# A change to a kernel

A Trainium2 kernel in raw Bass. Each change is traced through the code before it is run; then its result is given, and at the end why.

## The inputs

The reference program's inputs, by name, type and shape:

~~~text
x: float32 [3125, 256]
src: int32 [53125]
dst: int32 [53125]
L0_gnn_w: float32 [1]
L0_gnn_W1: float32 [64, 256]
L0_gnn_W2: float32 [32, 64]
L0_gnn_W3: float32 [256, 32]
L0_mix_Wq: float32 [256, 256]
L0_mix_Wkv: float32 [512, 256]
L0_mix_Wproj: float32 [256, 256]
L0_mix_bproj: float32 [256]
L0_ffn_router_w: float32 [8, 256]
L0_ffn_w1: float32 [8, 256, 256]
L0_ffn_b1: float32 [8, 256]
L0_ffn_w2: float32 [8, 256, 256]
L0_ffn_b2: float32 [8, 256]
~~~

## The kernel

This version passes the check below. Parts that the changes do not touch are left out, as marked.

~~~python
from contextlib import ExitStack
import concourse.bass as bass
import concourse.mybir as mybir
from concourse.alu_op_type import AluOpType as ALU
F32, F16, BF16 = mybir.dt.float32, mybir.dt.float16, mybir.dt.bfloat16
F32R = mybir.dt.float32r
I32, U32 = mybir.dt.int32, mybir.dt.uint32
ACT = mybir.ActivationFunctionType
AX_X = mybir.AxisListType.X
N, D = 3125, 256
NE = 53125
TP = 125
NT = N // TP
J = 5
G = NT // J
EC = NE // TP
P = 128
H1, H2 = 64, 32
NX = 8
# ... lines 20 to 24 left out
ROW = D + 6
PART, WIDE = ROW, ROW + D
TOKEN, NEXT, W_LOW, W_HIGH, MEAN, SPAN = range(D, D + 6)
W = 5
NG = N // W
NB = NG // TP
GT = TP // W
CODE = 16384
# ... lines 33 to 42 stand in the diff
NCH = 2 * MC
CAP = 27 * TP
FRONT = 2 * TP
NULLS = MC - -(-N // P)
RR = NX * CAP + NULLS * P
NOWHERE = 65536.0
# ... lines 49 to 54 stand in the diff
    xs = nc.dram_tensor("xs", (RR + (P - TP) * NT, ROW), F32, kind="Internal").ap()
    xs_next = nc.dram_tensor("xs_next", (RR, WIDE), F32, kind="Internal").ap()
    with ExitStack() as ctx:
        def sb(name, shape, dt=F32):
            return ctx.enter_context(nc.sbuf_tensor(name, shape, dt))
        def sem(name):
            return ctx.enter_context(nc.semaphore(name))
        bank = [ctx.enter_context(nc.psum_tensor(f"bank{i}", [P, 512], F32)) for i in range(8)]
        agg = bank[0:3]
        lg_ps = bank[3]
        m0, m1, h0, h1 = bank[4:8]
        y0, y1, spare = bank[0:3]
        spread_ps, mix_ps = h0, h1
# ... lines 68 to 74 stand in the diff
                self.t, self.at, self.words = sb(name, [P, words]), 0, words
            def restart(self, at=0):
                self.at = at
                return self
            def take(self, rows, n, dt=F32):
                words = n if dt in (F32, I32) else (n + 1) // 2
                v = self.t[0:rows, self.at:self.at + words]
                self.at += words
                assert self.at <= self.words
                return v if dt == F32 else v.bitcast(dt)[:, 0:n]
        rows = sb("rows", [P, NT, ROW])
        xb = rows[0:TP, :, 0:D]
        r = Region("region_z", NT * H1 + NT * 3 * H1 // 2)
        z = r.take(TP, NT * H1).rearrange("p (t h) -> p t h", t=NT)
# ... lines 89 to 103 stand in the diff
        ek = r.take(TP, 2 * D).rearrange("p (s d) -> p s d", s=2)
        rk = r.take(TP, 2 * D).rearrange("p (s d) -> p s d", s=2)
        kb = r.take(TP, 2 * D).rearrange("p (s d) -> p s d", s=2)
        assert r.at <= adjT_at + NT * P
        r.restart(adjT_at - 2 - NT * P // 2)
        eq = r.take(P, 4 * TP).rearrange("p (s n) -> p s n", s=2)
        rq = r.take(P, 4 * TP).rearrange("p (s n) -> p s n", s=2)
        assert r.at <= adjT_at - 2
# ... lines 112 to 118 stand in the diff
        hT = r.take(P, 2 * D).rearrange("p (s d) -> p s d", s=2)
# ... lines 120 to 122 left out
        expert_f, prior, first_row = (r.take(1, 2 * MC).rearrange("p (r c) -> p r c", r=2) for _ in range(3))
# ... lines 124 to 127 left out
        spill_rows = r.take(TP, 3 * H1, BF16).rearrange("p (s h) -> p s h", s=3)
# ... lines 129 to 131 left out
        spill_rhs = r.take(TP, N + 1, BF16)[:, 0:N]
# ... lines 133 to 144 left out
        r = Region("region_c", 3 * WROW + 3 * D // 2 + 260)
        dst_rows = r.take(TP, NB * EC, I32).rearrange("p (b n) -> p b n", b=NB)
        value = r.take(TP, NB * P).rearrange("p (b n) -> p b n", b=NB)
        inside = r.take(TP, NB * P, F16).rearrange("p (b n) -> p b n", b=NB)
# ... lines 149 to 163 stand in the diff
        b2all = sb("b2all", [P, NX, D], BF16)
# ... lines 165 to 168 left out
        wident = sb("wident", [TP, TP])
# ... lines 170 to 180 left out
        before = sb("before", [TP, TP], BF16)
# ... lines 182 to 205 left out
        unheld = sb("unheld", [P, 1])
# ... lines 207 to 213 stand in the diff
        ksum_of = sb("ksum_of", [P, 2, NH])
# ... lines 215 to 225 left out
        first = sb("first", [TP, J, 2])
# ... lines 227 to 238 left out
        edges_in, z_in, gnn_in, q_in, kv_in, mix_in, ffn_in = map(sem, (
            "edges_in", "z_in", "gnn_in", "q_in", "kv_in", "mix_in", "ffn_in"))
        x_in = [sem(f"x_in{g}") for g in range(G)]
        pool_set, pool_step, iotas_set, eps_set, dve_step, act_step = map(sem, (
            "pool_set", "pool_step", "iotas_set", "eps_set", "dve_step", "act_step"))
        stats_done, std_done, shift_done, xn_done, xn_added, bp_added = map(sem, (
            "stats_done", "std_done", "shift_done", "xn_done", "xn_added", "bp_added"))
        t1_ready, t1_copied, zk_ready, z_copied, q_read, q_ready, k_read = map(sem, (
            "t1_ready", "t1_copied", "zk_ready", "z_copied", "q_read", "q_ready", "k_read"))
        k_done, qp_done, ctx_used, ctx_ready, ctx_copied, ksum_done, ctx_turned, ctx_back = map(sem, (
            "k_done", "qp_done", "ctx_used", "ctx_ready", "ctx_copied", "ksum_done", "ctx_turned", "ctx_back"))
        heads_ready, heads_masked, mout_ready, mout_done = map(sem, (
            "heads_ready", "heads_masked", "mout_ready", "mout_done"))
        zstep, zparts_done, ztab_stored = map(sem, ("zstep", "zparts_done", "ztab_stored"))
        codes_done, codes_stored, diag_done, first_ready, row_done, rows_landed, start_done = map(sem, (
            "codes_done", "codes_stored", "diag_done", "first_ready", "row_done", "rows_landed", "start_done"))
        wins_landed = [sem(f"wins_landed{b}") for b in range(NB)]
        rows_in = [sem(f"rows_in{b}") for b in range(NB)]
        value_done, held_done, held_ready, turned, keys_done, spill_known = map(sem, (
            "value_done", "held_done", "held_ready", "turned", "keys_done", "spill_known"))
# ... lines 259 to 264 stand in the diff
        spill_copied, spill_landed, spill_step, spill_ready, spill_summed = map(sem, (
            "spill_copied", "spill_landed", "spill_step", "spill_ready", "spill_summed"))
        h1_done, h1_dve, g2_ready, h2_act, h2_dve = map(sem, ("h1_done", "h1_dve", "g2_ready", "h2_act", "h2_dve"))
        w_in, b2_in, b2_step, b2_done, rows_set, null_set, nulls_stored = map(sem, (
            "w_in", "b2_in", "b2_step", "b2_done", "rows_set", "null_set", "nulls_stored"))
        g3_ready, x2_done, stats2_done, var2_done, std2_done, shift2_done, tk_done = map(sem, (
            "g3_ready", "x2_done", "stats2_done", "var2_done", "std2_done", "shift2_done", "tk_done"))
        t3_ready, tkT_done, lg_ready, lg_read, diff_done, ex_done, oh_done, pos_ready, pos_read = map(sem, (
            "t3_ready", "tkT_done", "lg_ready", "lg_read", "diff_done", "ex_done", "oh_done", "pos_ready", "pos_read"))
        slot_done, cum_done, table_done = map(sem, (
            "slot_done", "cum_done", "table_done"))
        span_done, top_done, slot_known = sem("span_done"), sem("top_done"), sem("slot_known")
        sent, landed, spare_rows = sem("sent"), sem("landed"), sem("spare_rows")
        xch_in = [sem(f"xch_in{s}") for s in range(XB)]
        added = [sem(f"added{s}") for s in range(XB)]
# ... lines 280 to 294 stand in the diff
            return sum(2 if hi - lo == J else 1 for lo, hi in ROUT[:g])
        def pos_from(lo, hi):
            return h1[0:TP, lo * 2 * NX:hi * 2 * NX]
        def h2_at(lo, hi, step=1):
# ... lines 299 to 309 stand in the diff
        @block.sync
        def _(sp):
            def load_x(g):
                tiles = a["x"].rearrange("(g t p) d -> g p t d", p=TP, g=G)[g]
                sp.dma_start(xb[0:112, g * J:(g + 1) * J, :], tiles[0:112]).then_inc(x_in[g], 16)
                sp.dma_start(xb[112:TP, g * J:(g + 1) * J, :], tiles[112:TP]).then_inc(x_in[g], 16)
            for g in range(3):
                load_x(g)
            sp.dma_start(src, a["src"].rearrange("(p c) -> p c", p=TP)).then_inc(edges_in, 16)
            sp.dma_start(dst[:], a["dst"].rearrange("(p c) -> p c", p=TP)).then_inc(edges_in, 16)
            for g in range(3, G):
                load_x(g)
            sp.dma_start(wself[:], a["w"].rearrange("(a b) -> a b", a=1).to_broadcast([TP, 1])).then_inc(gnn_in, 16)
            sp.dma_start(w2g[0:H1, :], a["W2T"]).then_inc(gnn_in, 16)
            sp.dma_start(w2g[H1:2 * H1, :], a["W2T"]).then_inc(gnn_in, 16)
            for q in range(3):
# ... lines 326 to 332 stand in the diff
            sp.wait_ge(null_set, 1)
            sp.dma_start(rows[TP:P, :, :], null[0:P - TP, 0:ROW].rearrange("p (a d) -> p a d", a=1).to_broadcast(
                [P - TP, NT, ROW])).then_inc(spare_rows, 16)
            for to, w in ((xs, ROW), (xs_next, WIDE)):
                sp.dma_start(to[NX * CAP:RR, :].rearrange("(b p) d -> p b d", p=P),
                             null[:, 0:w].rearrange("p (a d) -> p a d", a=1).to_broadcast([P, NULLS, w])
                             ).then_inc(nulls_stored, 16)
            sp.wait_ge(keys_done, 2)
            sp.wait_ge(codes_stored, 16)
# ... lines 342 to 345 left out
            sp.dma_start(w_all[:, :, 4 * D:WROW], a["b1T"].rearrange("p (e k) -> p e k", e=NX)).then_inc(w_in, 16)
            sp.wait_ge(b2_step, 5)
            sp.wait_ge(rows_set, 3)
            for s in range(3):
# ... lines 350 to 363 stand in the diff
                if c >= XB:
                    sp.wait_ge(added[c % XB], c // XB * 16)
                if c < MC:
                    sp.dma_start(xch[:, c % XB, 0:ROW], xs[bass.ds(at, P), :]).then_inc(xch_in[c % XB], 16)
                else:
                    sp.wait_ge(landed, sp.value_load(need_of[0:1, c - MC:c - MC + 1], min_val=1, max_val=MC))
                    sp.dma_start(xch[:, c % XB, :], xs_next[bass.ds(at, P), :]).then_inc(xch_in[c % XB], 16)
            sp.wait_ge(table_done, 1)
            sp.wait_ge(nulls_stored, (2 + 2 * NX) * 16)
            sp.wait_ge(sent, NT * 16)
            for c in range(NCH):
                load_chunk(c)
            for s in range(XB):
                sp.wait_ge(added[s], len(range(s, NCH, XB)) * 16)
        @block.gpsimd
        def _(pool):
# ... lines 380 to 412 left out
            nc.gpsimd.memset(adj[:, 0, :, TP:P], 0.0).then_inc(pad_zeroed, 1)
# ... lines 414 to 432 left out
            def keep(t):
                pool.wait_ge(xn_done, t + 1)
                nc.gpsimd.tensor_scalar(xb[:, t, :], xb[:, t, :], rstd1[:, t:t + 1], shift[:, t:t + 1], ALU.mult,
                                        ALU.add).then_inc(xn_added, 1)
            def split_z(g):
                here = slice(g * J, (g + 1) * J)
# ... lines 439 to 449 stand in the diff
                if t == 8:
# ... lines 451 to 539 left out
        @block.scalar
# ... lines 541 to 547 stand in the diff
            nc.scalar.activation(std[:, 0:J], mv[:, 0:J, 1], ACT.Sqrt, bias=epsc[:]).then_inc(std_done, 1)
            def copy_transposed(t):
                act.wait_ge(t1_ready, t + 1)
                if t >= 2:
                    act.wait_ge(q_ready, t - 1)
                nc.scalar.copy(xnT[:, t % 2, :, :], m0[:, 0:CB].rearrange("p (k n) -> p k n", k=2)
                               ).then_inc(t1_copied, 1)
            def read_projections(t):
                s = t % 2
                act.wait_ge(zk_ready, t + 1)
                nc.scalar.copy(z[:, t, :], (y0, y1)[s][0:TP, 0:H1]).then_inc(z_copied, 1)
# ... lines 559 to 561 left out
                nc.scalar.activation(rk[:, s, :], (y0, y1)[s][0:TP, H1:H1 + D], ACT.Relu).then_inc(k_read, 1)
                act.wait_ge(q_ready, t + 1)
                if t >= 2:
                    act.wait_ge(qp_done, t - 1)
                nc.scalar.activation(eq[:, s, :], (h0, h1)[s][:, 0:CB], ACT.Exp)
                nc.scalar.activation(rq[:, s, :], (h0, h1)[s][:, 0:CB], ACT.Relu).then_inc(q_read, 1)
            def store_chunks(n):
                t, i = divmod(n, NBLK)
                lo, hi = BLOCKS[i]
# ... lines 571 to 576 stand in the diff
                to = adj[:, t % 2, :, 0:TP].rearrange("p t (c u) -> p c t u", u=W)[:, lo:hi, :, :]
                nc.scalar.copy(to, count_bank(n)[:, 0:w * TP].rearrange("p (c t u) -> p c t u", c=w, t=NT)
# ... lines 579 to 590 left out
            for n in range(NBLK, NBLK * NT):
                if n == 2 * NBLK + 3:
                    act.wait_ge(mout_ready, 1)
# ... lines 594 to 608 stand in the diff
                if g >= 2:
# ... lines 610 to 615 left out
            def normalize_tokens(g):
                lo, hi = ROUT[g]
                act.wait_ge(shift2_done, g + 1)
                for j in range(hi - lo):
                    nc.scalar.activation(xb[:, lo + j, :], x2[:, g % 3, j, :], ACT.Identity,
                                         scale=rstd2[:, g % 2, j:j + 1], bias=shift2[:, g % 2, j:j + 1]).then_inc(tk_done, 1)
            def copy_tokens(g):
                n = ROUT[g][1] - ROUT[g][0]
                wide = min(n, 4) * TP
# ... lines 625 to 630 stand in the diff
                    act.wait_ge(t3_ready, turned_to(g + 1))
                    nc.scalar.copy(tkT[:, g % 2, :, 4 * TP:5 * TP], h0[:, 0:CB].rearrange("p (k n) -> p k n", k=2)
# ... lines 633 to 637 left out
            for g in range(NR):
# ... lines 639 to 648 stand in the diff
                act.wait_ge(xt_ready, c + 1)
# ... lines 650 to 675 left out
        def _(dve):
# ... lines 677 to 727 left out
            def find_rows():
# ... lines 729 to 731 left out
                first = setup_ps[0:TP, 0:TP].rearrange("p (a n) -> p a n", a=1).to_broadcast([TP, NB, TP])
# ... lines 733 to 763 left out
            def make_keys(second):
# ... lines 765 to 772 left out
                got = setup_ps[:, 0:n]
# ... lines 774 to 888 left out
            def mix_add(t):
                dve.wait_ge(mix_ready, t + 1)
                dve.wait_ge(bp_added, t + 1)
                nc.vector.tensor_tensor(xb[:, t, :], xb[:, t, :], mix_ps[0:TP, 0:D], ALU.add
                                        ).then_inc(mix_added, 1)
# ... lines 894 to 902 left out
            with dve.If(dve.value_load(spill[0:1, 0:1], min_val=0, max_val=1) > 0):
                dve.wait_ge(summed, NT)
                with dve.Fori(0, EC) as c:
# ... lines 906 to 911 left out
                    nc.vector.tensor_tensor(
                        spill_rhs.rearrange("p (t l) -> p t l", t=NT),
# ... lines 914 to 916 left out
                dve.wait_ge(spill_summed, EC)
# ... lines 918 to 932 stand in the diff
                lo, hi = ROUT[g]
# ... lines 934 to 950 stand in the diff
                    last = nc.vector.bn_aggr(rows[0:TP, lo + j, MEAN:SPAN + 1], stats2[:, g % 2, j, :])
                last.then_inc(var2_done, 1)
            def scale(g):
                lo, hi = ROUT[g]
                n = hi - lo
                dve.wait_ge(std2_done, g + 1)
                if g >= 2:
                    dve.wait_ge(tk_done, ROUT[g - 2][1])
# ... lines 959 to 961 left out
            def choose(g):
# ... lines 963 to 965 left out
                nc.vector.tensor_copy(lg[:, 0:n, :].rearrange("p j x -> p (j x)"), lg_ps[0:TP, 0:n * NX]
                                      ).then_inc(lg_read, 1)
                dve.wait_ge(lg_read, g + 1)
# ... lines 969 to 974 left out
                nc.vector.tensor_tensor(ex[:, 0:n], top[:, 0:n, 1], top[:, 0:n, 0], ALU.subtract).then_inc(diff_done, 1)
# ... lines 976 to 1078 left out
        def _(pe):
            def zero(ps, start):
                w = ps.shape[-1]
                return nc.tensor.matmul(ps, zeros[:, 0:ps.shape[0]], zeros[:, 0:w], start=start, stop=not start,
                                        skip_group_check=True)
            def keep_clock(ps, n):
                for _ in range(n):
                    nc.tensor.matmul(ps[:], ones16[:], zeros[:], start=True, stop=True)
# ... lines 1087 to 1172 left out
            zero(ctx_ps[0], False)
            zero(ctx_ps[1], False).then_inc(ctx_ready, 1)
            def add_up(t, i):
                if i == 0:
                    pe.wait_ge(turned_in[t % 2], (t // 2 + 1) * 16)
# ... lines 1178 to 1195 stand in the diff
                                            start=(c == 0), stop=(c == 1))
                return last
            def spread(t):
                pe.wait_ge(widened, t + 1)
                if t >= 1:
                    pe.wait_ge(qn_done, t)
# ... lines 1202 to 1207 left out
            def attend(t):
                pe.wait_ge(qn_done, t + 1)
                if t >= 1:
                    pe.wait_ge(mix_added, t)
# ... lines 1212 to 1220 left out
            for i in range(NBLK):
                count_chunks(NBLK + i)
                if i == 2:
                    pe.wait_ge(ctx_copied, 1)
                    for c in range(2):
                        for k in range(2):
                            at = (2 * c + k) * P
                            last = nc.tensor.transpose(mix_ps[:, at:at + P], keyed[:, c, k * P:(k + 1) * P], ident[:])
                    last.then_inc(ctx_turned, 1)
# ... lines 1230 to 1234 left out
            for c in range(2):
                for k in range(2):
                    e = H1 + D + c * P
                    last = nc.tensor.matmul(mix_ps[:, c * P:(c + 1) * P], wzkv[:, k, e:e + P],
# ... lines 1239 to 1250 stand in the diff
                        for c in range(2):
# ... lines 1252 to 1308 stand in the diff
                    pe.wait_ge(tk_done, lo + j + 1)
                    for k in range(2):
                        ps = (m0, m1)[k][:, j * TP:(j + 1) * TP] if j < 4 else h0[:, k * TP:(k + 1) * TP]
# ... lines 1312 to 1317 stand in the diff
                pe.wait_ge(tkT_done, copies_to(g + 1))
                if g == 0:
# ... lines 1320 to 1325 stand in the diff
                                                rw[:, k, :], start=(k == 0), stop=(k == 1))
                last.then_inc(lg_ready, 1)
            def positions(g):
                lo, hi = ROUT[g]
                n = 2 * NX
                pe.wait_ge(oh_done, g + 1)
                if g >= 1:
                    pe.wait_ge(pos_read, g)
                for t in range(lo, hi):
                    later = oh[:, t, :, :].rearrange("p (a r) x -> p a (r x)", a=1).to_broadcast([TP, NT - t, n])
                    nc.tensor.matmul(pos_from(t + 1, NT + 1).rearrange("p (j n) -> p j n", n=n),
                                     ones16[0:TP, 0:TP], later, start=False, stop=(t == NT - 1), skip_group_check=True)
# ... lines 1338 to 1362 stand in the diff
                if c >= 2:
# ... lines 1364 to 1424 left out
~~~

## The check

Each version is built for the chip and then run in the instruction-level simulator with its race detector on. The run must end, and the outputs must be finite and agree with the reference within bounds. A version can fail by a data race, a semaphore race, a deadlock, NaN or inf, wrong values, a read of memory that it has not written, or a refusal by the build. The simulator fills memory that was never written with NaN and refuses most reads of bytes that still belong to an earlier tile.

## Change 1, to the kernel above

~~~diff
--- before.py
+++ after.py
@@ -33,10 +33,14 @@
 KW = 126
 BLOCKS = [(0, 4), (4, 8), (8, 12), (12, 16), (16, 20), (20, 24), (24, 25)]
 NBLK = len(BLOCKS)
-HALF_TILES = 12
 MC = 31
-ROUT = [(0, 2), (2, 7), (7, 12), (12, 17), (17, 22), (22, 25)]
+ROUT = [(0, 3), (3, 8), (8, 13), (13, 17), (17, 22), (22, 25)]
 NR = len(ROUT)
+NOW = 17
+LATE = NT - NOW
+BLOCK = 4
+NOW_PAIRS = [((0, 4), (8, 12)), ((4, 8), (12, 16))]
+UNITS = 3 * NT
 BEHIND = 3
 EARLY_COUNTS = {21: (0,), 22: (1, 2), 23: (3, 4), 24: (5, 6)}
 XB = 8
@@ -49,6 +53,7 @@
 CTX0 = 128
 assert CAP >= FRONT + N and FRONT >= P and CAP % TP == 0
 assert NG == NB * TP and GT * W == TP and NE % TP == 0
+assert NOW == 4 * BLOCK + 1 and LATE == 2 * BLOCK and ROUT[3][1] == NOW
 def build(nc, a, out):
     ztab = nc.dram_tensor("ztab", (N, 3 * H1), BF16, kind="Internal").ap()
     codes = nc.dram_tensor("codes", (NE, 1), F32, kind="Internal").ap()
@@ -68,7 +73,6 @@
         ctx_ps = (lg_ps[:, CTX0:CTX0 + D + 1], spare[:, 0:D + 1])
         setup_ps = m1
         den_ps = h0[0:TP, CB:CB + NH]
-        by_token = [y0[0:TP, 0:D], y1[0:TP, 0:D], spare[0:TP, 0:D], y0[0:TP, D:2 * D], y1[0:TP, D:2 * D]]
         xt_ps, hid_ps, y_ps = (y0, y1), (m0, m1), (h0, h1)
         class Region:
             def __init__(self, name, words):
@@ -89,15 +93,32 @@
         zparts = r.take(TP, NT * 3 * H1, BF16).rearrange("p (t s h) -> p t s h", t=NT, s=3)
         r.restart()
         h2T = r.take(3 * H2, 2 * G * TP)
+        HOME = LATE * P // 2
+        def homes(region, at, n):
+            region.restart(at)
+            return [region.take(P, LATE * P, BF16).rearrange("p (t n) -> p t n", t=LATE) for _ in range(n)]
         r = Region("region_q", NT * 2 * TP)
         qp_all = r.take(P, NT * 2 * TP).rearrange("p (t n) -> p t n", t=NT)
+        homes_q = homes(r, 0, 11)
+        r = Region("region_p", 4 * D + 2 * (H1 + 2 * D))
+        wq = r.take(P, 2 * D).rearrange("p (k n) -> p k n", k=2)
+        wzkv = r.take(P, 2 * (H1 + 2 * D)).rearrange("p (k n) -> p k n", k=2)
+        wp_at = r.at
+        wp = r.take(P, 2 * D).rearrange("p (k n) -> p k n", k=2)
+        home_wq, *homes_wzkv = homes(r, 0, 3)
+        assert r.at <= wp_at
+        home_wp, = homes(r, wp_at, 1)
+        r = Region("region_r", HOME)
+        zr = r.take(TP, J * H1).rearrange("p (j h) -> p j h", j=J)
+        home_zr, = homes(r, 0, 1)
         r = Region("region_a", GT * (KW + P) + 2 * NT * P + 2)
         koh = r.take(P, 2 * GT * KW, BF16).rearrange("p (s c n) -> p s c n", s=2, c=GT)
         loh = r.take(P, 2 * GT * P, BF16).rearrange("p (s c n) -> p s c n", s=2, c=GT)
         adj = r.take(P, 2 * NT * P, BF16).rearrange("p (s t n) -> p s t n", s=2, t=NT)
         r.take(P, 2)
         adjT_at = r.at
-        adjT = r.take(P, 2 * NT * P, BF16).rearrange("p (s t n) -> p s t n", s=2, t=NT)
+        adjT = r.take(P, 2 * NOW * P, BF16).rearrange("p (s t n) -> p s t n", s=2, t=NOW)
+        homes_a = homes(r, r.at, 2)
         r.restart(adjT_at)
         xn = r.take(TP, 4 * (D + 1)).rearrange("p (s d) -> p s d", s=4)
         xnT = r.take(P, 4 * TP).rearrange("p (s k n) -> p s k n", s=2, k=2)
@@ -112,7 +133,7 @@
         r.restart()
         xch = r.take(P, XB * WIDE).rearrange("p (s d) -> p s d", s=XB)
         r.restart()
-        h1T = r.take(P, (HALF_TILES + 1) * TP)
+        h1T = r.take(P, (3 * BLOCK + 1) * TP)
         x2 = r.take(TP, 3 * J * D).rearrange("p (s j d) -> p s j d", s=3, j=J)
         tkT = r.take(P, 4 * J * TP).rearrange("p (s k n) -> p s k n", s=2, k=2)
         xT = r.take(P, 2 * D).rearrange("p (s d) -> p s d", s=2)
@@ -149,15 +170,15 @@
         keyf = r.take(P, NG)
         r.restart()
         keyed = r.take(P, 2 * D).rearrange("p (c d) -> p c d", c=2)
+        home_keyed, *homes_c = homes(r, 0, 7)
         r.restart()
         wc = r.take(P, 3 * WROW).rearrange("p (s f) -> p s f", s=3)
         b2c = r.take(P, 3 * D, BF16).rearrange("p (s f) -> p s f", s=3)
+        later = [*homes_c, home_wq, *homes_a, *homes_wzkv, home_wp, home_keyed, home_zr, *homes_q]
+        assert len(homes_c) == 6 and len(later) == NT
         dst = sb("dst", [TP, EC], I32)
         tile_of = sb("tile_of", [TP, EC])
         local = sb("local", [TP, EC])
-        wq = sb("wq", [P, 2, D])
-        wzkv = sb("wzkv", [P, 2, H1 + 2 * D])
-        wp = sb("wp", [P, 2, D])
         w2g = sb("w2g", [2 * H1, H2])
         w3g = sb("w3g", [3 * H2, D])
         rw = sb("rw", [P, 2, NX])
@@ -207,7 +228,6 @@
         spill = sb("spill", [P, 1], I32)
         keys = sb("keys", [P, NG, 2], BF16)
         locs = sb("locs", [P, NG, 2], BF16)
-        zr = sb("zr", [TP, J, H1])
         mout = sb("mout", [P, 2, D])
         mctx = sb("mctx", [P, 2, P])
         ksum = sb("ksum", [P, 2])
@@ -259,6 +279,7 @@
         pad_zeroed, wident_done, koh_done, loh_done, chunk_ready, adj_done = map(sem, (
             "pad_zeroed", "wident_done", "koh_done", "loh_done", "chunk_ready", "adj_done"))
         turned_in = [sem(f"turned_in{s}") for s in range(2)]
+        late_in = [sem(f"late_in{s}") for s in range(2)]
         summed, agg_ready = map(sem, ("summed", "agg_ready"))
         den_ready, den_inv, widened, den_spread, qn_done, mix_ready, mix_added = map(sem, (
             "den_ready", "den_inv", "widened", "den_spread", "qn_done", "mix_ready", "mix_added"))
@@ -280,15 +301,36 @@
         xt_ready, xT_done, w_copied, hid_ready, gelu_done, y_ready, ys_done = map(sem, (
             "xt_ready", "xT_done", "w_copied", "hid_ready", "gelu_done", "y_ready", "ys_done"))
         passed, restored, below_done = sem("passed"), sem("restored"), sem("below_done")
+        def half_of(tile):
+            return tile // (2 * BLOCK) if tile < NOW - 1 else 0 if tile < NOW else (tile - NOW) // BLOCK
         def column(tile):
-            return (tile % HALF_TILES) * TP if tile < 2 * HALF_TILES else HALF_TILES * TP
+            if tile < NOW - 1:
+                return tile % (2 * BLOCK) * TP
+            return 3 * BLOCK * TP if tile < NOW else (2 * BLOCK + (tile - NOW) % BLOCK) * TP
         def rows_of(tile):
-            half = tile // HALF_TILES if tile < 2 * HALF_TILES else 0
-            return half * H1, (half + 1) * H1
+            return half_of(tile) * H1, (half_of(tile) + 1) * H1
+        def sum_out(tile, n):
+            first, end = rows_of(tile)
+            if tile == NOW - 1:
+                return lg_ps[first:end, 0:n * TP]
+            at = column(tile) % (BLOCK * TP)
+            return agg[column(tile) // (BLOCK * TP)][first:end, at:at + n * TP]
+        def extra_of(g):
+            lo, hi = ROUT[g]
+            return hi - 1 if (hi - lo) % 2 else hi
         def quad_of(tile):
             g = [lo <= tile < hi for lo, hi in ROUT].index(True)
-            j = tile - ROUT[g][0]
-            return slice(j % 3 * H2, (j % 3 + 1) * H2), max(2 * g - 1, 0) + j // 3
+            lo = ROUT[g][0]
+            slot = sum((end - start) // 2 for start, end in ROUT[:g])
+            q, at = (2, slot) if tile == extra_of(g) else ((tile - lo) % 2, slot + (tile - lo) // 2)
+            return slice(q * H2, (q + 1) * H2), at
+        def by_token(tile):
+            g = [lo <= tile < hi for lo, hi in ROUT].index(True)
+            lo = ROUT[g][0]
+            if tile == extra_of(g):
+                return lg_ps[0:TP, D:2 * D]
+            j = tile - lo
+            return (y0, y1)[j % 2][0:TP, j // 2 * D:(j // 2 + 1) * D]
         def copies_to(g):
             return sum(3 if hi - lo == J else 2 for lo, hi in ROUT[:g])
         def turned_to(g):
@@ -299,11 +341,6 @@
             return h2T.rearrange("p (s n) -> p s n", n=TP)[:, lo:hi:step, :]
         def ps_at(ps, lo, hi, step=1):
             return ps[:, 0:4 * TP].rearrange("p (s n) -> p s n", n=TP)[:, lo:hi:step, :]
-        def block_out(i):
-            if i == NBLK - 1:
-                return lg_ps[0:H1, 0:TP]
-            half = i // 3
-            return agg[i % 3][half * H1:(half + 1) * H1, 0:4 * TP]
         def count_bank(n):
             return m1 if n < NBLK else (m0, m1)[(n - NBLK) % 2]
         block = ctx.enter_context(nc.Block())
@@ -326,7 +363,7 @@
                 sp.dma_start(w3g[q * H2:(q + 1) * H2, :], a["W3T"]).then_inc(gnn_in, 16)
             sp.dma_start(b2own[:], a["b2"].rearrange("e (q f) -> (e q) f", f=NX * D // P)).then_inc(b2_in, 16)
             sp.dma_start(bp[:], a["bp"].rearrange("(a d) -> a d", a=1).to_broadcast([TP, D])).then_inc(mix_in, 16)
-            sp.dma_start(wp[:], a["WpT"].rearrange("(k p) h -> p k h", p=P)).then_inc(mix_in, 16)
+            sp.dma_start(wp, a["WpT"].rearrange("(k p) h -> p k h", p=P)).then_inc(mix_in, 16)
             sp.wait_ge(codes_done, 1)
             sp.dma_start(codes.rearrange("(p c) a -> p (c a)", p=TP), code).then_inc(codes_stored, 16)
             sp.dma_start(rw[:], a["rT"].rearrange("(k p) h -> p k h", p=P)).then_inc(ffn_in, 16)
@@ -350,14 +387,30 @@
                 sp.dma_start(b2all[s:s + 1, :, :].rearrange("a e d -> a (e d)"), b2part[:, s, :]).then_inc(b2_done, 16)
             sp.wait_ge(xn_done, NT)
             sp.wait_ge(ctx_used, NT)
+            def home_free(t):
+                if t == 6:
+                    sp.wait_ge(q_ready, NT)
+                elif t == 9:
+                    sp.wait_ge(heads_ready, 1)
+                elif t == 11:
+                    sp.wait_ge(mout_ready, 1)
+                elif t == 12:
+                    sp.wait_ge(ctx_turned, 1)
+                elif t == 13:
+                    sp.wait_ge(zparts_done, G)
+                elif t >= NT - len(homes_q):
+                    sp.wait_ge(qn_done, -(-(t - NT + len(homes_q) + 1) * HOME // (2 * TP)))
             for t in range(NT):
                 sp.wait_ge(adj_done, NBLK * (t + 1))
                 if t >= 2:
                     sp.wait_ge(summed, t - 1)
-                sp.dma_start_transpose(adjT[:, t % 2, :, :], adj[:, t % 2, :, :]).then_inc(turned_in[t % 2], 16)
-                if 2 <= t < 2 + 2 * NX:
-                    r2, e = divmod(t - 2, NX)
-                    to, w = ((xs, ROW), (xs_next, WIDE))[r2]
+                sp.dma_start_transpose(adjT[:, t % 2, :, :], adj[:, t % 2, 0:NOW, :]).then_inc(turned_in[t % 2], 16)
+                home_free(t)
+                if t >= 2:
+                    sp.wait_ge(late_in[t % 2], t // 2 * 16)
+                sp.dma_start_transpose(later[t], adj[:, t % 2, NOW:NT, :]).then_inc(late_in[t % 2], 16)
+            for to, w in ((xs, ROW), (xs_next, WIDE)):
+                for e in range(NX):
                     sp.dma_start(to[e * CAP + FRONT - P:e * CAP + FRONT, :], null[:, 0:w]).then_inc(nulls_stored, 16)
             def load_chunk(c):
                 at = sp.value_load(row_of[0:1, c:c + 1], min_val=0, max_val=RR - P)
@@ -439,11 +492,11 @@
                 pool.wait_ge(z_copied, (g + 1) * J)
                 nc.gpsimd.tensor_copy(zparts[:, here, 0, :], z[:, here, :]).then_inc(zstep, 1)
                 pool.wait_ge(zstep, g * 3 + 1)
-                nc.gpsimd.tensor_tensor(zr[:], z[:, here, :], zparts[:, here, 0, :], ALU.subtract).then_inc(zstep, 1)
+                nc.gpsimd.tensor_tensor(zr, z[:, here, :], zparts[:, here, 0, :], ALU.subtract).then_inc(zstep, 1)
                 pool.wait_ge(zstep, g * 3 + 2)
-                nc.gpsimd.tensor_copy(zparts[:, here, 1, :], zr[:]).then_inc(zstep, 1)
+                nc.gpsimd.tensor_copy(zparts[:, here, 1, :], zr).then_inc(zstep, 1)
                 pool.wait_ge(zstep, g * 3 + 3)
-                nc.gpsimd.tensor_tensor(zparts[:, here, 2, :], zr[:], zparts[:, here, 1, :],
+                nc.gpsimd.tensor_tensor(zparts[:, here, 2, :], zr, zparts[:, here, 1, :],
                                         ALU.subtract).then_inc(zparts_done, 1)
             for t in range(NT):
                 keep(t)
@@ -541,7 +594,7 @@
         def _(act):
             act.dma_start(wzkv[:, :, 0:H1], a["W1T"].rearrange("(k p) h -> p k h", p=P)).then_inc(z_in, 16)
             act.dma_start(wzkv[:, :, H1:H1 + 2 * D], a["WkvT"].rearrange("(k p) h -> p k h", p=P)).then_inc(kv_in, 16)
-            act.dma_start(wq[:], a["WqT"].rearrange("(k p) h -> p k h", p=P)).then_inc(q_in, 16)
+            act.dma_start(wq, a["WqT"].rearrange("(k p) h -> p k h", p=P)).then_inc(q_in, 16)
             act.wait_ge(eps_set, 1)
             nc.scalar.activation(warm[:], epsc[:], ACT.Sqrt)
             act.wait_ge(stats_done, 1)
@@ -571,6 +624,7 @@
                 act.wait_ge(chunk_ready, n + 1)
                 if t >= 2 and i == 0:
                     act.wait_ge(turned_in[t % 2], t // 2 * 16)
+                    act.wait_ge(late_in[t % 2], t // 2 * 16)
                 if t < 2 and i == 0:
                     act.wait_ge(pad_zeroed, t + 1)
                 w = hi - lo
@@ -594,15 +648,18 @@
                     nc.scalar.copy(mout[:].rearrange("p c d -> p (c d)"), mix_ps[:]).then_inc(mout_done, 1)
                 store_chunks(n)
             act.wait_ge(agg_ready, 1)
-            for j in range(2):
-                nc.scalar.activation(h1T[:, j * 4 * TP:(j + 1) * 4 * TP], agg[j][:, 0:4 * TP], ACT.Relu
-                                     ).then_inc(h1_done, 1)
+            nc.scalar.activation(h1T[:, 0:BLOCK * TP], agg[0][:, 0:BLOCK * TP], ACT.Relu).then_inc(h1_done, 1)
             act.wait_ge(g2_ready, 1)
             nc.scalar.activation(h2_at(0, 3)[0:64], ps_at(m0, 0, 3)[0:64], ACT.Relu)
-            nc.scalar.activation(h2_at(1, 2)[64:96], ps_at(m0, 1, 2)[64:96], ACT.Relu).then_inc(h2_act, 1)
-            act.wait_ge(g2_ready, 3)
-            nc.scalar.activation(h2_at(5, 9)[0:64], ps_at(h0, 0, 4)[0:64], ACT.Relu)
-            nc.scalar.activation(h2_at(5, 9, 2)[64:96], ps_at(h0, 0, 4, 2)[64:96], ACT.Relu).then_inc(h2_act, 1)
+            nc.scalar.activation(h2_at(0, 2)[64:96], ps_at(m0, 0, 2)[64:96], ACT.Relu).then_inc(h2_act, 1)
+            def late_first():
+                act.wait_ge(agg_ready, 2)
+                nc.scalar.activation(h1T[:, 2 * BLOCK * TP:3 * BLOCK * TP], agg[2][:, 0:BLOCK * TP], ACT.Relu
+                                     ).then_inc(h1_done, 1)
+            def late_second():
+                act.wait_ge(g2_ready, 3)
+                nc.scalar.activation(h2_at(7, 10)[0:64], ps_at(spare, 0, 3)[0:64], ACT.Relu)
+                nc.scalar.activation(h2_at(7, 10, 2)[64:96], ps_at(spare, 0, 3, 2)[64:96], ACT.Relu).then_inc(h2_act, 1)
             def token_scale(g):
                 lo, hi = ROUT[g]
                 act.wait_ge(var2_done, g + 1)
@@ -625,6 +682,9 @@
                 if g >= 2:
                     act.wait_ge(lg_ready, g - 1)
                 act.wait_ge(t3_ready, turned_to(g) + 1)
+                if g == 0:
+                    act.wait_ge(late_in[0], (NT + 1) // 2 * 16)
+                    act.wait_ge(late_in[1], NT // 2 * 16)
                 for k, ps in enumerate((m0, m1)):
                     nc.scalar.copy(tkT[:, g % 2, k, 0:wide], ps[:, 0:wide]).then_inc(tkT_done, 1)
                 if n == J:
@@ -639,10 +699,14 @@
                 n = ROUT[g][1] - ROUT[g][0]
                 if g + 1 < NR:
                     normalize_tokens(g + 1)
+                if g == 2:
+                    late_second()
                 act.wait_ge(diff_done, g + 1)
                 nc.scalar.activation(ex[:, 0:n], ex[:, 0:n], ACT.Exp).then_inc(ex_done, 1)
                 if g + 1 < NR:
                     copy_tokens(g + 1)
+                if g == 1:
+                    late_first()
                 if g + 2 < NR:
                     token_scale(g + 2)
             def copy_x(c):
@@ -918,15 +982,14 @@
             def relu(to, got):
                 return nc.vector.tensor_scalar(to, got, 0.0, None, ALU.max)
             dve.wait_ge(agg_ready, 1)
-            relu(h1T[:, 2 * 4 * TP:3 * 4 * TP], agg[2][:, 0:4 * TP])
-            relu(h1T[0:H1, 3 * 4 * TP:3 * 4 * TP + TP], lg_ps[0:H1, 0:TP]).then_inc(h1_dve, 1)
+            relu(h1T[:, BLOCK * TP:2 * BLOCK * TP], agg[1][:, 0:BLOCK * TP])
+            relu(h1T[0:H1, 3 * BLOCK * TP:3 * BLOCK * TP + TP], lg_ps[0:H1, 0:TP]).then_inc(h1_dve, 1)
             mix_add(NT - 1)
             dve.wait_ge(g2_ready, 2)
-            relu(h2_at(3, 5)[0:64], ps_at(m1, 0, 2)[0:64])
+            relu(h2_at(3, 6)[0:64], ps_at(m1, 0, 3)[0:64])
             relu(h2_at(3, 4)[64:96], ps_at(m1, 0, 1)[64:96])
-            relu(h2_at(9, 10)[64:96], ps_at(m1, 2, 3)[64:96]).then_inc(h2_dve, 1)
-            dve.wait_ge(g2_ready, 4)
-            relu(h2_at(9, 10)[0:64], ps_at(h1, 0, 1)[0:64]).then_inc(h2_dve, 1)
+            relu(h2_at(6, 7)[0:32], ps_at(m1, 3, 4)[0:32])
+            relu(h2_at(6, 7)[32:64], ps_at(h0, 0, 1)[32:64]).then_inc(h2_dve, 1)
             def chain(ins):
                 link(ins)
             def add_graph(g):
@@ -934,17 +997,23 @@
                 if g >= 3:
                     dve.wait_ge(tk_done, ROUT[g - 3][1])
                 dve.wait_ge(g3_ready, hi)
-                for j in range(min(3, hi - lo)):
-                    both = hi - lo > j + 3
-                    end = j + 4 if both else j + 1
-                    got = (y0, y1, spare)[j][0:TP, 0:(1 + both) * D].rearrange("p (j d) -> p j d", d=D)
-                    nc.vector.scalar_tensor_tensor(x2[:, g % 3, j:end:3, :], got, 0.0, xb[:, lo + j:lo + end:3, :],
-                                                   ALU.max, ALU.add).then_inc(x2_done, 1 + both)
                 known = lo
-                for t in sorted(range(lo, hi), key=lambda t: ((t - lo) % 3, t)):
-                    if t - lo < 3:
-                        known += 2 if t + 3 < hi else 1
-                        dve.wait_ge(x2_done, known)
+                order = []
+                for j in range(2):
+                    end = min(j + 4, extra_of(g) - lo)
+                    mine = list(range(lo + j, lo + end, 2))
+                    got = (y0, y1)[j][0:TP, 0:len(mine) * D].rearrange("p (j d) -> p j d", d=D)
+                    nc.vector.scalar_tensor_tensor(x2[:, g % 3, j:end:2, :], got, 0.0, xb[:, lo + j:lo + end:2, :],
+                                                   ALU.max, ALU.add).then_inc(x2_done, len(mine))
+                    known += len(mine)
+                    order += [(t, known) for t in mine]
+                if extra_of(g) < hi:
+                    t = extra_of(g)
+                    nc.vector.scalar_tensor_tensor(x2[:, g % 3, t - lo, :], by_token(t), 0.0, xb[:, t, :], ALU.max,
+                                                   ALU.add).then_inc(x2_done, 1)
+                    order.append((t, hi))
+                for t, known in order:
+                    dve.wait_ge(x2_done, known)
                     nc.vector.bn_stats(stats2[:, g % 2, t - lo, :], x2[:, g % 3, t - lo, :]).then_inc(stats2_done, 1)
                 dve.wait_ge(stats2_done, hi)
                 for j in range(hi - lo):
@@ -1178,18 +1247,21 @@
                 if t == 0 and i == 0:
                     pe.wait_ge(zparts_done, G)
                     pe.wait_ge(wident_done, 1)
-                last = None
                 for part in range(3):
-                    for b in ((i, i + 3) if i < 3 else (NBLK - 1,)):
-                        lo, hi = BLOCKS[b]
-                        last = nc.tensor.matmul(block_out(b), zparts[:, t, part, :], adjT[0:TP, t % 2, lo:hi, 0:TP],
-                                                start=False, stop=False, skip_group_check=True)
-                if i == 3:
-                    first, end = rows_of(t)
-                    to = agg[(t % HALF_TILES) // 4][first:end, (t % 4) * TP:(t % 4 + 1) * TP] if t < NT - 1 else \
-                        lg_ps[0:H1, 0:TP]
-                    last = nc.tensor.matmul(to, z[:, t, :], wident[:], start=False, stop=False, skip_group_check=True)
-                    last.then_inc(summed, 1)
+                    for lo, hi in (NOW_PAIRS[i] if i < 2 else [(NOW - 1, NOW)]):
+                        nc.tensor.matmul(sum_out(lo, hi - lo), zparts[:, t, part, :], adjT[0:TP, t % 2, lo:hi, 0:TP],
+                                         start=False, stop=False, skip_group_check=True)
+                if i == 2:
+                    nc.tensor.matmul(sum_out(t, 1), z[:, t, :], wident[:], start=False, stop=False,
+                                     skip_group_check=True).then_inc(summed, 1)
+            def add_later(first, end):
+                for t, part in (divmod(u, 3) for u in range(first, end)):
+                    if part == 0:
+                        pe.wait_ge(late_in[t % 2], (t // 2 + 1) * 16)
+                    for lo in (0, BLOCK):
+                        nc.tensor.matmul(sum_out(NOW + lo, BLOCK), zparts[:, t, part, :],
+                                         later[t][0:TP, lo:lo + BLOCK, 0:TP], start=False, stop=False,
+                                         skip_group_check=True)
             def denominators(t):
                 for c in range(2):
                     last = nc.tensor.matmul(den_ps[:, 0:NH], qp_all[:, t, c * TP:(c + 1) * TP], ksum_of[:, c, :],
@@ -1239,12 +1311,10 @@
                                             mout[:, c, k * P:(k + 1) * P], start=(k == 0), stop=(k == 1))
             last.then_inc(heads_ready, 1)
             spread(0)
-            for t in range(1, NT + 1):
+            for t in range(1, NT):
                 for i in range(NBLK):
                     if t + 1 < NT:
                         count_chunks(NBLK * (t + 1) + i)
-                    if i < 4:
-                        add_up(t - 1, i)
                     if t == 1 and i == 2:
                         pe.wait_ge(mix_in, 32)
                         pe.wait_ge(heads_masked, 1)
@@ -1252,57 +1322,71 @@
                             last = nc.tensor.matmul(mix_ps[:, c * D:(c + 1) * D], mctx[:, c, :], wp[:, c, :],
                                                     start=True, stop=True)
                         last.then_inc(mout_ready, 1)
-                    if t < NT and i == 4:
+                    if i == (4 if t == 1 else 0):
                         spread(t)
+                    if 2 <= i < 5:
+                        add_up(t - 1, i - 2)
                     if t == 1 and i == 6:
                         pe.wait_ge(mout_done, 1)
-                    if i == 6 and t < NT:
+                    if i == 6:
                         attend(t - 1)
+            add_later(0, 12)
+            for i in range(3):
+                add_up(NT - 1, i)
             with pe.If(pe.value_load(spill[0:1, 0:1], min_val=0, max_val=1) > 0):
                 with pe.Fori(0, EC) as c:
                     pe.wait_ge(spill_ready, c + 1)
                     for part in range(3):
-                        for b, (lo, hi) in enumerate(BLOCKS):
-                            last = nc.tensor.matmul(block_out(b), spill_rows[:, part, :], spill_rhs[:, lo * TP:hi * TP],
-                                                    start=False, stop=False, skip_group_check=True)
+                        for lo, hi in (*NOW_PAIRS[0], *NOW_PAIRS[1], (NOW - 1, NOW), (NOW, NOW + BLOCK), (NOW + BLOCK, NT)):
+                            last = nc.tensor.matmul(sum_out(lo, hi - lo), spill_rows[:, part, :],
+                                                    spill_rhs[:, lo * TP:hi * TP], start=False, stop=False,
+                                                    skip_group_check=True)
                     last.then_inc(spill_summed, 1)
-            for ps in agg:
-                zero(ps[:, 0:4 * TP], False)
+            for ps in agg[0:2]:
+                zero(ps[:, 0:BLOCK * TP], False)
             zero(lg_ps[:, 0:TP], False).then_inc(agg_ready, 1)
             attend(NT - 1)
+            add_later(12, 15)
             pe.wait_ge(adj_done, NBLK * NT)
-            keep_clock(m0, 3)
             def graph2(ps, tiles, first):
                 for t in tiles:
                     half, end = rows_of(t)
                     q, at = quad_of(t)
-                    to = 2 if t == NT - 1 else at - first
-                    last = nc.tensor.matmul(ps[q, to * TP:(to + 1) * TP], w2g[half:end, :],
+                    last = nc.tensor.matmul(ps[q, (at - first) * TP:(at - first + 1) * TP], w2g[half:end, :],
                                             h1T[half:end, column(t):column(t) + TP], start=True, stop=True)
-                last.then_inc(g2_ready, 1)
-            pe.wait_ge(h1_done, 2)
-            graph2(m0, range(0, 7), 0)
+                return last
+            pe.wait_ge(h1_done, 1)
             pe.wait_ge(h1_dve, 1)
-            graph2(m1, (7, 8, 9, 10, 11, 24), 3)
-            graph2(h0, range(12, 22), 5)
-            pe.wait_ge(mix_added, NT)
-            graph2(h1, range(22, 24), 9)
+            graph2(m0, range(0, 8), 0).then_inc(g2_ready, 1)
+            graph2(h0, range(16, 17), 6)
+            graph2(m1, range(8, 16), 3).then_inc(g2_ready, 1)
+            add_later(15, 18)
+            def graph2_late():
+                pe.wait_ge(h1_done, 2)
+                graph2(spare, range(NOW, NOW + BLOCK), 7)
+                zero(spare[:, BLOCK * TP:512], False)
+                graph2(spare, range(NOW + BLOCK, NT), 7).then_inc(g2_ready, 1)
             def graph3(g):
                 lo, hi = ROUT[g]
-                pe.wait_ge(h2_act, 1 if g < 3 else 2)
-                if g >= 2:
-                    pe.wait_ge(h2_dve, 1 if g < NR - 1 else 2)
+                if g < 2:
+                    pe.wait_ge(h2_act, 1)
+                elif g < 4:
+                    pe.wait_ge(h2_dve, 1)
+                else:
+                    pe.wait_ge(h2_act, 2)
                 if g >= 1:
                     pe.wait_ge(x2_done, lo)
                 for t in range(lo, hi):
+                    if t == extra_of(g) and g >= 2:
+                        pe.wait_ge(lg_read, g - 1)
                     q, at = quad_of(t)
-                    nc.tensor.matmul(by_token[t - lo], h2T[q, at * TP:(at + 1) * TP], w3g[q, :],
+                    nc.tensor.matmul(by_token(t), h2T[q, at * TP:(at + 1) * TP], w3g[q, :],
                                      start=True, stop=True).then_inc(g3_ready, 1)
-            def transpose_tokens(g):
+            def transpose_tokens(g, units):
                 lo, hi = ROUT[g]
                 if g == 0:
-                    pe.wait_ge(h2_act, 2)
-                    pe.wait_ge(h2_dve, 2)
+                    pe.wait_ge(h2_act, 1)
+                    pe.wait_ge(h2_dve, 1)
                 else:
                     pe.wait_ge(tkT_done, copies_to(g))
                 for j in range(hi - lo):
@@ -1312,6 +1396,8 @@
                         last = nc.tensor.transpose(ps, xb[:, lo + j, k * P:(k + 1) * P], ident[0:TP, 0:TP])
                     if j in (3, hi - lo - 1):
                         last.then_inc(t3_ready, 1)
+                    elif units:
+                        add_later(units + j, units + j + 1)
                     else:
                         nc.tensor.matmul(h0[:, P * 2:P * 4], ones16[:], zeros[:, 0:P * 2], start=True, stop=True)
             def logits(g):
@@ -1320,6 +1406,8 @@
                     pe.wait_ge(ffn_in, 16)
                 else:
                     pe.wait_ge(lg_read, g)
+                if g + 1 < NR:
+                    pe.wait_ge(x2_done, ROUT[g + 1][1])
                 for j in range(ROUT[g][1] - ROUT[g][0]):
                     for k in range(2):
                         last = nc.tensor.matmul(lg_ps[0:TP, j * NX:(j + 1) * NX], tkT[:, g % 2, k, j * TP:(j + 1) * TP],
@@ -1338,25 +1426,39 @@
                 nc.tensor.matmul(pos_from(lo, hi), before[:], oh[:, lo:hi].rearrange("p j r x -> p (j r x)"),
                                  start=False, stop=True, skip_group_check=True).then_inc(pos_ready, 1)
             graph3(0)
-            keep_clock(lg_ps, 7)
+            add_later(18, 24)
             graph3(1)
-            keep_clock(lg_ps, 7)
-            transpose_tokens(0)
+            add_later(24, 33)
+            transpose_tokens(0, 0)
             pe.wait_ge(cum_done, 1)
+            pe.wait_ge(mix_added, NT)
             nc.tensor.matmul(pos_from(0, NT + 1).rearrange("p (j n) -> p j n", n=2 * NX), ones16[0:TP, 0:TP],
                              cum[:].rearrange("p (a n) -> p a n", a=1).to_broadcast([TP, NT + 1, 2 * NX]),
                              start=True, stop=False, skip_group_check=True)
-            keep_clock(lg_ps, 4)
+            add_later(33, 39)
             logits(0)
-            for g in range(NR):
+            graph3(2)
+            add_later(39, 45)
+            transpose_tokens(1, 45)
+            positions(0)
+            add_later(48, 57)
+            logits(1)
+            graph3(3)
+            add_later(57, 63)
+            transpose_tokens(2, 63)
+            positions(1)
+            add_later(66, UNITS)
+            zero(spare[:, 0:BLOCK * TP], False).then_inc(agg_ready, 1)
+            logits(2)
+            graph2_late()
+            for g in range(2, NR):
+                if g + 1 < NR:
+                    transpose_tokens(g + 1, 0)
                 if g + 2 < NR:
                     graph3(g + 2)
-                if g + 1 < NR:
-                    transpose_tokens(g + 1)
                 positions(g)
                 if g + 1 < NR:
-                    pe.wait_ge(lg_read, g + 1)
-                    keep_clock(lg_ps, 3)
+                    keep_clock(spare, 3)
                     logits(g + 1)
             def turn_rows(c):
                 pe.wait_ge(xch_in[c % XB], (c // XB + 1) * 16)
~~~

### Trace

1. Hunks in order.
- Constants: `ROUT` becomes (0,3),(3,8),(8,13),(13,17),(17,22),(22,25); `NOW`=17, `LATE`=8, `BLOCK`=4, `UNITS`=75.
- Regions: eleven homes in region_q, four in the new region_p, one in region_r, two in region_a, seven in region_c; `adjT` shrinks to 17 tiles.
- `wq`, `wzkv`, `wp`, `zr` become views. `late_in[2]` is new.
- Layout: `column`, `rows_of`, `sum_out`, `extra_of`, `quad_of`, `by_token` replace the old layout and `block_out`.
- SP: two transposes per tile, `home_free`, null stores moved behind the loop.
- ACT: a second slot wait, `late_first`, `late_second`, a `late_in` wait before `tkT`.
- DVE: new relu pieces and a new `add_graph`.
- PE: `add_up`, `add_later`, `graph2_late`, `graph3`, `logits` waits, `spread` at i=0.

2. Region arithmetic. `HOME` = 8*128/2 = 512 words. region_p: wq 0..512, wzkv 512..1600, wp 1600..2112; three homes end at 1536 and home_wp ends at 2112. region_q: 11*512 = 5632 of 6250. region_a: 3150+3200+3200+2 = 9552, `adjT` 2176 more gives 11728, two homes end at 12752, exactly 25*254+6400+2. region_c needs 3584; 3*WROW is at least 3072, plus 384+260 = 3716. The list has 6+1+2+2+1+1+1+11 = 25 homes. The growth is 352 words, small.

3. Is each home free when SP fills it? t=0..5 lie above `keyed`, over setup data; SP has waited `keys_done` 2 and `ctx_used` NT. t=6 is wq, behind `q_ready` NT. t=7,8 lie over projection scratch, behind `ctx_used`. t=9,10 are wzkv, whose last printed reader increments `heads_ready`. t=11 is wp, behind `mout_ready`. t=12 is keyed, behind `ctx_turned`. t=13 is zr, behind `zparts_done` G. t=14 waits `qn_done` ceil(512/250)=3; t=24 waits ceil(5632/250)=23. Whether the normalised q is stored apart from `qp_all` is in left-out lines.

4. Does SP block the count loop? ACT storing tile 24 waits `late_in[0]` 192, so tile 22's late copy, which needs `qn_done` ceil(9*512/250)=19. PE issued `spread(18)` long before. At t=23 the wait is 21, and `spread(20)` precedes it. No cycle appears there.

5. DMA counts. SP waits `late_in[t % 2]` at t//2*16 before the next on that semaphore, so one is in flight each. `turned_in` is protected by `summed` t-1. Both transposes issue from SP, one stream. Within regions each destination offset is a multiple of 32 bytes (38208, 46912, 6400, slot stride 4352); the base addresses are not printed.

6. PSUM of the sums. `sum_out(0,4)` is agg[0] rows 0:32, `sum_out(8,4)` agg[0] rows 32:64; 4 and 12 go to agg[1]; 16 to lg_ps; 17: column 1000, agg[2] rows 0:32; 21: rows 32:64. The self term of t=20 lands at 1375%500=375. All use K=125, so no row-tile clash. The units 0-12, 12-15, 15-18, 18-24, 24-33, 33-39, 39-45, 45-48, 48-57, 57-63, 63-66, 66-75 cover 75 once each.

7. Does `h2T` overwrite live `zparts`? h2T is words 0..1250 of region_z; zparts starts at 800, 48 words per tile. Slot 6 (750..875) covers tiles 0 and 1. DVE writes it after `g2_ready` 2, and `add_later(0, 12)` has already used tiles 0..3 in PE order. Slots 7..9 reach tile 9; `late_second` waits `g2_ready` 3, behind unit 74. This overlap is closed by those waits.

8. Does `tkT` hit `adj`? tkT is 5465..7965, adj begins at 6350. `copy_tokens(0)` waits `late_in[0]` 208 and `late_in[1]` 192, all 13 and 12 copies. x2 ends at 5465 and h1T at 1625, over koh and loh, whose readers precede `agg_ready` on PE.

9. Slots of graph2. Group bases are 0,1,3,5,7,9. m0 takes tiles 0..7: q0/q1 at 0,1,2, q2 at 0 (tile 2) and 1 (tile 7); ACT copies 0..3 and 0..2. m1 takes 8..15: q0 at 3..6, q1 at 3..5, q2 at 3; tile 16 is q1 at 6 in h0. DVE's four relus match. Spare: 17..24 give q0/q1 at 7,8,9 and q2 at 7 and 9; the step-2 copy matches.

10. Row tiles. The Trainium skill, page PSUM, says two different row tiles of one tiling mode writing one bank × quadrant at the same time collide. `graph2_late` writes both halves into spare; `zero(spare[:, BLOCK * TP:512], False)` is issued between with all rows. In graph3, q0 goes to y0, q1 to y1, q2 to lg_ps, one row tile per bank.

11. Engine against engine in lg_ps. Logits sit at columns below 40, the extra token at 256. graph3(2) waits `lg_read` 1, graph3(4) waits 3, graph3(5) waits 4; graph3(3) has no extra (`extra_of`=17). `logits(g)` waits `x2_done` ROUT[g+1][1]: 8, 13, 17, 22, 25, with graph3(g+1) issued earlier each time. graph3(1) waits x2_done 3.

12. Spare against ACT. `late_first` waits `agg_ready` 2; the next PE write of spare waits `h1_done` 2. `keep_clock(spare, 3)` follows graph3(4), which waits `h2_act` 2.

13. Is there a cycle through the late work? ACT at g=1 does exp, copy_tokens(2), then late_first. PE before agg_ready 2 needs oh_done 2 and tk_done 13, both earlier. At g=2, normalize_tokens(3) needs scale(3), fed by token_scale(3) and graph3(3); then late_second. PE transpose 3 needs tk_done 17, earlier on ACT. ACT runs normalize(g+1) before exp(g), which suggests that DVE finishes add_graph(g+1) before choose(g) completes, as the new logits wait wants; the DVE call order itself is left out.

14. `add_graph` for g=0: j=0 covers [0], j=1 [1], then tile 2; counts 1,2,3. g=1: [3,5],[4,6],7; counts 5,7,8. g=3: four tiles, 15,17. Slices and PSUM widths agree. h1 (mix_ps) is reused after `mix_added` NT.

15. One thinner place: `spill_rhs` scratch is ordered by `summed`, not by the late copy of tile 23. Its address is unprinted and its branch is conditional, so no finding follows. `spread` at i=0 relies on unprinted DVE order too.

16. Nothing printed yields a fault. The riskiest new access is h2T slot 6 over zparts tiles 0 and 1, closed by `add_later(0, 12)` ahead of `g2_ready`. The residue is a possible hang from hidden DVE order, or a race over hidden buffers. A pass is forecast.

Verdict before the run: it passes the check (chance of passing: 74 in 100).

### Result

The version failed with a data race.

~~~text
PsumBankConflict: PSUM bank conflict (core 0): PE WRITE(bank2) and the earlier PE WRITE(bank2) both use PSUM bank 2, partitions 0-31, and nothing orders them: the earlier instruction is PE instruction #1705 and engine PE is only synchronized with PE instructions through #1692. PSUM collision: two Tensor Engine matmuls from different row tiles (stationary operands at SBUF partitions 0 and 64, tiling mode 64x32) write the same PSUM bank quadrant (partitions 0-31 and 0-31) without ordering. The PE array runs different row tiles of one tiling mode concurrently; on trn2 this is NRT error 1004 (PSUM_COLLISION) at 4 or more fp32 columns per matmul and silently wrong sums at 1-2 columns.
Prior Instruction I-8838 :  PE Matmult out=[dt.float32@bank2_set+125:[[512, 32], [1, 125]]] in=[dt.float32@region_a_set+1250:[[12752, 64], [1, 125]], dt.float32@w2g_set:[[32, 64], [1, 32]]] start_tensor_calc=True stop_tensor_calc=True tile_size=(64, 32) tile_position=(0, 0) 
Current Instruction I-8842 :  PE Matmult out=[dt.float32@bank2_set+250:[[512, 32], [1, 125]]] in=[dt.float32@region_a_set+817253:[[12752, 64], [1, 125]], dt.float32@w2g_set+2048:[[32, 64], [1, 32]]] start_tensor_calc=True stop_tensor_calc=True tile_size=(64, 32) tile_position=(64, 0) 
~~~

## Trying a fix

The message pairs two writes of `graph2_late` into `spare` (bank 2), partitions 0-31. I-8838 (#1705) reads `h1T` column 1250: tile 19, row tile 0, output column 125. I-8842 reads 817253 - 64 * 12752 = 1125: tile 22, row tile 64, output column 250. The last ordering wait is `h1_done` 2, which reaches back to the `zero` with `agg_ready`; ten `logits(2)` matmuls and tiles 17, 18 and 19 after it fit #1692 and #1705. The change's `zero(spare[:, BLOCK * TP:512], False)` between the halves carries no wait, so step 10 trusted queue order. A repair can be a completion wait or an explicit drain between halves, or separate banks; the wait keeps the layout. Tiles 0-7, 8-15 and 16 use one half per bank, and `graph3` one row tile per bank, so no other printed place needs it.

~~~diff
--- before.py
+++ after.py
@@ -658,5 +658,5 @@
                                      ).then_inc(h1_done, 1)
             def late_second():
-                act.wait_ge(g2_ready, 3)
+                act.wait_ge(g2_ready, 4)
                 nc.scalar.activation(h2_at(7, 10)[0:64], ps_at(spare, 0, 3)[0:64], ACT.Relu)
                 nc.scalar.activation(h2_at(7, 10, 2)[64:96], ps_at(spare, 0, 3, 2)[64:96], ACT.Relu).then_inc(h2_act, 1)
@@ -1364,6 +1364,6 @@
             def graph2_late():
                 pe.wait_ge(h1_done, 2)
-                graph2(spare, range(NOW, NOW + BLOCK), 7)
-                zero(spare[:, BLOCK * TP:512], False)
+                graph2(spare, range(NOW, NOW + BLOCK), 7).then_inc(g2_ready, 1)
+                pe.wait_ge(g2_ready, 3)
                 graph2(spare, range(NOW + BLOCK, NT), 7).then_inc(g2_ready, 1)
             def graph3(g):
~~~

Tile 20 now raises `g2_ready` to 3 on completion, and PE waits for it before tile 21, so the matmuls of row tile 0 are finished before row tile 64 writes. The second half raises it to 4, which ACT awaits; the waits for 1 and 2 keep their meaning. No later instruction is needed for PE's own wait, so it adds no cycle. The main risk is a second fault in the later routing code, hidden until now. Chance of passing: 82 in 100.

The patched version passed the check.

The run confirms that a completion wait between the two halves is enough for the check; the patched version was not run on a chip. The patch cures the fault: `pe.wait_ge(g2_ready, 3)` gives the order that was missing. It gives up any overlap of the two groups on the array and holds tile 21 as well, whose q2 output meets no earlier quadrant. Dropping the `zero` was not tested alone.

## Why change 1 failed

The Trainium skill's page PSUM decides the case: different row tiles may not access one PSUM bank at the same time, and software has to synchronise them. Before the change no bank of `graph2` held both halves of `h1T`: m0 and m1 had half 0, h0 and h1 half 1. Queue order was therefore enough.

On a chip, direct neighbours of this kind raise error 1004 at four or more columns. Here a matmul over all rows lies between, and no printed page says whether that holds the second group back. The harm is unclear, not run.

The trace in hindsight. Step 10 went wrong. It found the place, "`graph2_late` writes both halves into spare", then closed it because the `zero` "is issued between with all rows". It assumed that a full-height matmul orders the row tiles around it. The PSUM page leaves the synchronisation to software, and the code between the two `graph2(spare, ...)` calls held no wait.

Step 9 had the slot layout right, with q0 at 7, 8 and 9, but did not pair slot with half. Step 12 ordered ACT against PE on this bank, but none of its waits lies between the two halves, so they do not order the halves against each other. Step 16 then named an `h2T` overlap with `zparts` as the riskiest access, which does not exist, and left the two-half bank out. The counts for `qn_done`, units and slots hold.

Some region and row counts do not hold, because steps 2, 5, 6 and 7 count with 32 where `H1` is 64. In step 2, `wzkv` takes words 512..1664 and `wp` 1664..2176, and the growth from `zr` is 512 - 320 = 192 words, not 352. The offset 6400 in step 5 should be 6656, which is still a multiple of 32. In step 6 the halves are rows 0:64 and 64:128. In step 7 `zparts` starts at word 1600 and takes 96 words per tile, so `h2T` (0..1250) lies over `z` alone, whose printed PE reads, the self terms in `add_up`, come before `g2_ready`. None of these slips caused the failure.

To carry over. When a relayout lets matmuls from different row tiles of one tiling mode write one PSUM bank, list row tile and output quadrant per matmul. Groups that share a quadrant need ordering between them, such as a semaphore wait or an explicit drain, or banks of their own. Do not count an intervening full-row matmul as that ordering.
